# A change to a kernel

A Trainium2 kernel in raw Bass. Each change is traced through the code before it is run; then its result is given, and at the end why.

## The inputs

From the reference program:

~~~python
kernel_name = 'mk_recurrent_d2_jaxref_r8_8e7c6c'
~~~

The reference program's inputs, by name, type and shape:

~~~text
L0_attn_x: float32 [1, 2048, 128]
L0_attn_Wq: float32 [128, 128]
L0_attn_bq: float32 [128]
L0_attn_Wk: float32 [128, 128]
L0_attn_bk: float32 [128]
L0_attn_Wv: float32 [128, 128]
L0_attn_bv: float32 [128]
L0_ffn_Wqkv: float32 [384, 128]
L0_ffn_bqkv: float32 [384]
L0_ffn_Wo: float32 [128, 128]
L0_ffn_bo: float32 [128]
L0_ffn_g1: float32 [128]
L0_ffn_be1: float32 [128]
L0_ffn_g2: float32 [128]
L0_ffn_be2: float32 [128]
L0_ffn_Wg: float32 [8, 128]
L0_ffn_W1: float32 [8, 128, 512]
L0_ffn_b1: float32 [8, 512]
L0_ffn_W2: float32 [8, 512, 128]
L0_ffn_b2: float32 [8, 128]
L1_attn_W_qkv: float32 [128, 384]
L1_attn_W_out: float32 [128, 128]
L1_ffn_g1: float32 [128]
L1_ffn_g2: float32 [128]
L1_ffn_Wq: float32 [128, 128]
L1_ffn_Wkc: float32 [32, 128]
L1_ffn_Wvc: float32 [32, 128]
L1_ffn_Wo: float32 [128, 128]
L1_ffn_Wr: float32 [8, 128]
L1_ffn_expert_bias: float32 [8]
L1_ffn_sW1: float32 [128, 128]
L1_ffn_sW2: float32 [128, 128]
L1_ffn_sW3: float32 [128, 128]
L1_ffn_eW1: float32 [8, 128, 128]
L1_ffn_eW2: float32 [8, 128, 128]
L1_ffn_eW3: float32 [8, 128, 128]
~~~

## The kernel

This version passes the check below. Parts that the changes do not touch are left out, as marked.

~~~python
from contextlib import ExitStack
import concourse.bass as bass
from concourse import mybir
P = 128
T = 2048
NT = T // P
D = 128
F32 = mybir.dt.float32
F32R = mybir.dt.float32r
I32 = mybir.dt.int32
U32 = mybir.dt.uint32
ALU = mybir.AluOpType
ACT = mybir.ActivationFunctionType
AX = mybir.AxisListType
E0 = 8
F0 = 512
FC0 = F0 // P
GROUP = 4
WINDOWS = -(-(NT + E0 - 1) // GROUP) * GROUP
GROUPS = WINDOWS // GROUP
NEG = -1.0e30
CS = 64
# ... lines 23 to 26 left out
HG = 4
# ... lines 28 to 30 left out
HM = 4
# ... lines 32 to 44 left out
QUERY_SLOT = 9
TURN_SLOT = 13
E1 = 8
ES = E1 + 1
# ... lines 49 to 54 stand in the diff
    def __init__(self, tensor, size):
        self.tensor, self.size, self.at = tensor, size, 0
    def reset(self, at=0):
        self.at = at
# ... lines 59 to 69 left out
class Link:
    def __init__(self, engine, sem):
        self.engine, self.sem, self.n = engine, sem, 0
    def mark(self, ins):
        self.n += 1
        ins.then_inc(self.sem, 1)
    def wait(self):
        self.engine.wait_ge(self.sem, self.n)
    def __call__(self, ins):
        self.mark(ins)
        self.wait()
# ... lines 81 to 98 left out
def cuts(sizes):
    at, found = 0, []
    for n in sizes:
        found.append((at, at + n))
        at += n
    return found
def bass_recurrent_two_layers(nc, A, out):
    with ExitStack() as ctx:
        def sb(name, shape, dt=F32):
            return ctx.enter_context(nc.sbuf_tensor(name, shape, dt))
        def sem(name):
            return ctx.enter_context(nc.semaphore(name))
# ... lines 111 to 116 left out
        xn = sb("xn", [P, NT, D])
        xnT = sb("xnT", [P, T])
# ... lines 119 to 123 left out
        s0 = sb("s0", [P, NT, D])
        w0 = sb("w0", [P, 5 * D])
        cols0 = sb("cols0", [P, 3])
        rows0 = sb("rows0", [P, 6 * D])
        bv_row, bo_row, g1_row, be1_row, g2_row, be2_row = (rows0[:, n * D:(n + 1) * D] for n in range(6))
# ... lines 129 to 135 left out
        before = sb("before", [P, P])
# ... lines 137 to 141 left out
        stats = sb("stats", [P, NT, 6])
        mv = sb("mv", [P, NT, 2])
        vare = sb("vare", [P, NT])
# ... lines 145 to 154 stand in the diff
        scanmask = sb("scanmask", [P, E0, NT])
        cnt_i = sb("cnt_i", [P, E0], I32)
        pad = sb("pad", [P, E0])
        end = sb("end", [P, E0])
        base = sb("base", [P, E0])
        slot_f = sb("slot_f", [P, NT])
        slot = sb("slot", [P, NT], U32)
# ... lines 162 to 172 left out
        rinv = sb("rinv", [P, NT])
# ... lines 174 to 178 left out
        moe = vfT[:, :].rearrange("p (t d) -> p t d", t=NT)
# ... lines 180 to 189 left out
        shift = sb("shift", [P, NT])
        each_group = [slice(TG * g, TG * (g + 1)) for g in range(NG)]
# ... lines 192 to 248 left out
        s_x = [sem(f"s_x{g}") for g in range(NG)]
        s_w0 = sem("s_w0"); s_rows0 = sem("s_rows0"); s_wexp = sem("s_wexp")
        s_const = sem("s_const"); s_zero = sem("s_zero"); s_zeroed = sem("s_zeroed")
        dve_step = sem("dve_step"); pool_step = sem("pool_step"); act_step = sem("act_step")
        var_ready = [sem(f"var{n}_ready") for n in range(5)]
        rstd_ready = [sem(f"rstd{n}_ready") for n in range(5)]
# ... lines 255 to 260 stand in the diff
        xg_loaded = sem("xg_loaded"); xg_turned = sem("xg_turned"); xgT_ready = sem("xgT_ready")
        h_done = sem("h_done"); hb_ready = sem("hb_ready"); h_turned = sem("h_turned"); hT_ready = sem("hT_ready")
        o_done = sem("o_done"); og_ready = sem("og_ready"); og_stored = sem("og_stored")
        gathered = [sem(f"gathered{g}") for g in range(NG)]
        s_out = sem("s_out"); fin_ready = sem("fin_ready")
        s_w1 = sem("s_w1")
        zn_ready = sem("zn_ready"); z_ready = sem("z_ready"); g_ready = sem("g_ready"); x1_ready = sem("x1_ready")
# ... lines 268 to 285 left out
        def window_experts(engine, i):
            _, e = nc.values_load_multi_w_load_instructions(
                wexp[0:1, bass.ds(i * GROUP, GROUP)], engines=(engine,), min_val=0, max_val=E0 - 1,
                skip_runtime_bounds_check_because="wexp is a count of experts, and taken to at most E0 - 1")
            return e
        small = NT // 2
        scores_of = lambda i: ps[:, 4 + (2 * (i % 2) if i < small else 0):8, :].rearrange("p b c -> p (b c)")[:, 0:(i + 1) * P]
        prob_flat = prob.rearrange("p a b -> p (a b)")
        prob_of = lambda i: prob_flat[:, i % 4 * (T // 2):][:, 0:(i + 1) * P] if i < small else prob[:, i % 2, 0:(i + 1) * P]
# ... lines 295 to 321 stand in the diff
        def _(sp):
            for g, r in enumerate(each_group):
                sp.dma_start(x[:, r, :], A["x"].rearrange("(t p) d -> p t d", p=P)[:, r, :]).then_inc(s_x[g], 16)
            sp.dma_start(w0[:, :], A["w0"]).then_inc(s_w0, 16)
            sp.dma_start(cols0[:, :], A["cols0"]).then_inc(s_w0, 16)
            sp.dma_start(wgT[:, :], A["wgT"]).then_inc(s_w0, 16)
            sp.dma_start(rows0[:, :], A["rows0"].partition_broadcast(P)).then_inc(s_rows0, 16)
            sp.wait_ge(s_zero, 1)
            sp.dma_start(slots_in.rearrange("(w p) d -> p w d", p=P),
                         zeros[:, :].unsqueeze(1).broadcast_to([P, WINDOWS, D])).then_inc(s_zeroed, 16)
# ... lines 332 to 343 left out
            sp.dma_start(xg[:, :, :], rin[:, 0:GROUP, :]).then_inc(xg_loaded, 16)
            with sp.Fori(1, GROUPS) as i:
                sp.wait_ge(xg_turned, i)
                sp.dma_start(xg[:, :, :], rin[:, bass.ds(i * GROUP, GROUP), :]).then_inc(xg_loaded, 16)
                sp.wait_ge(og_ready, i * GROUP)
                sp.dma_start(rout[:, bass.ds((i - 1) * GROUP, GROUP), :], og[:, :, :]).then_inc(og_stored, 16)
            sp.wait_ge(og_ready, GROUPS * GROUP)
            sp.dma_start(rout[:, (GROUPS - 1) * GROUP:GROUPS * GROUP, :], og[:, :, :]).then_inc(og_stored, 16)
            sp.wait_ge(og_stored, 16 * GROUPS)
# ... lines 353 to 355 left out
            sp.wait_ge(x1_ready, NG)
# ... lines 357 to 367 left out
        def _(pool):
# ... lines 369 to 372 left out
            link.mark(pool.memset(causal[:, :], 0.0))
            link.mark(pool.memset(scanmask[:, :, :], 1.0))
            link(pool.memset(mhalf[:, :], -0.5))
            link.mark(pool.affine_select(out=ident[:, :], in_=ident[:, :], compare_op=ALU.not_equal, fill=1.0,
                                         base=0, pattern=[[-1, P]], channel_multiplier=1))
            link.mark(pool.affine_select(out=before[:, :], in_=before[:, :], compare_op=ALU.is_gt, fill=0.0,
                                         base=0, pattern=[[1, P]], channel_multiplier=-1))
# ... lines 380 to 386 stand in the diff
            link(pool.memset(ones[:, :], 1.0))
            pool.sem_inc(s_const, 1)
            def inverse_deviation(n, g, eps):
# ... lines 390 to 396 stand in the diff
                    link(pool.tensor_tensor(shift[:, r], mv[:, r, 0], rstd[:, r], ALU.mult))
                    pool.tensor_scalar(shift[:, r], shift[:, r], -1.0, None, ALU.mult).then_inc(rstd_ready[n], 1)
            def inverse_root(n, g, eps):
                r = each_group[g]
                pool.wait_ge(var_ready[n], TG * (g + 1))
                link(pool.tensor_tensor(msq[:, r], mv[:, r, 0], mv[:, r, 0], ALU.mult))
                link(pool.tensor_tensor(msq[:, r], msq[:, r], mv[:, r, 1], ALU.add))
                link(pool.tensor_scalar(vare[:, r], msq[:, r], eps, None, ALU.add))
# ... lines 405 to 410 stand in the diff
            for c in range(2):
                v_ = amask[CS * c:CS * (c + 1), :]
                link(pool.affine_select(out=v_, in_=v_, compare_op=ALU.is_ge, fill=MASKED / SC1,
                                             base=0, pattern=[[-1, CS]], channel_multiplier=1))
            for g in range(D // 32):
                m_ = mask4[32 * g:32 * (g + 1), :]
                link(pool.affine_select(out=m_, in_=m_, compare_op=ALU.is_ge, fill=0.0,
                                        base=0, pattern=[[-D1, HG]], channel_multiplier=1))
                link(pool.affine_select(out=m_, in_=m_, compare_op=ALU.is_ge, fill=0.0,
                                             base=D1 - 1, pattern=[[D1, HG]], channel_multiplier=-1))
            for h in range(2):
                hv = vmask[CS * h:CS * (h + 1), :].rearrange("p (n two d) -> p n two d", two=2, d=D1)
# ... lines 423 to 430 stand in the diff
            for t in range(NT):
                pool.indirect_dma_start(out=slots_in[:, :], out_offset=bass.IndirectOffsetOnAxis(ap=slot[:, t:t + 1], axis=0),
                                        in_=y[:, t, :], in_offset=None).then_inc(scattered, 16)
            pool.wait_ge(og_stored, 16 * GROUPS)
            def gather(g):
                for t in range(TG * g, TG * (g + 1)):
                    pool.indirect_dma_start(out=moe[:, t, :], out_offset=None, in_=slots_out[:, :],
                                            in_offset=bass.IndirectOffsetOnAxis(ap=slot[:, t:t + 1], axis=0)).then_inc(gathered[g], 16)
            gather(0)
            for step in range(1, NG + 3):
                if step < NG:
                    gather(step)
                if step - 1 < NG:
                    inverse_deviation(2, step - 1, 1e-5)
                if 0 <= step - 3 < NG:
                    inverse_deviation(3, step - 3, 1e-5)
            pool.wait_ge(rstd_ready[3], NG)
            link(pool.tensor_tensor(msq[:, :], mv[:, :, 1], rstd[:, :], ALU.mult))
            link(pool.tensor_tensor(msq[:, :], msq[:, :], rstd[:, :], ALU.mult))
            link(pool.tensor_scalar(msq[:, :], msq[:, :], 1e-6, None, ALU.add))
            pool.tensor_tensor(rstdq[:, :], msq[:, :], mhalf[:, :], ALU.pow).then_inc(rstdq_ready, 1)
            pool.wait_ge(s_w1, 80)
            pool.tensor_scalar(wmq, wmq, rg1_col[:, 0:1], None, ALU.mult).then_inc(wmq_ready, 1)
            pool.wait_ge(x1_ready, NG)
# ... lines 455 to 468 left out
            pool.tensor_tensor(vsum[:, :, :].rearrange("p t (h d) -> p (t h) d", d=D1),
                               vsum[:, :, :].rearrange("p t (h d) -> p (t h) d", d=D1),
                               sig[:, :, :].rearrange("p t h -> p (t h)").unsqueeze(2).broadcast_to([P, NT * H1, D1]),
                               ALU.mult).then_inc(cross_ready, 1)
# ... lines 473 to 506 left out
        def _(dve):
            link = Link(dve, dve_step)
            def variances(n, g, src):
                for t in range(TG * g, TG * (g + 1)):
                    link.mark(dve.bn_stats(stats[:, t, :], src[:, t, :]))
                link.wait()
                for t in range(TG * g, TG * (g + 1)):
                    dve.bn_aggr(mv[:, t, :], stats[:, t, :]).then_inc(var_ready[n], 1)
            def normalise(n, g, src, dst, ready=None):
                dve.wait_ge(var_ready[n], TG * (g + 1))
                dve.wait_ge(rstd_ready[n], g + 1)
                for t in range(TG * g, TG * (g + 1)):
                    ins = dve.tensor_scalar(dst[:, t, :], src[:, t, :], mv[:, t, 0:1], rstd[:, t:t + 1],
                                            ALU.subtract, ALU.mult)
                    if ready is None:
                        link.mark(ins)
                    else:
                        ins.then_inc(ready, 1)
                if ready is None:
                    link.wait()
            def drain(k, dst):
                dve.wait_ge(d_filled, k + 1)
                dve.tensor_copy(dst, bank(k % 2)[:, 0:dst.free_size()] if len(dst.shape) == 2 else bank(k % 2)).then_inc(d_drained, 1)
            for g in range(NG + 2):
                if g < NG:
                    dve.wait_ge(s_x[g], 16)
                    variances(0, g, x)
                if 0 <= g - 1 < NG:
# ... lines 535 to 558 stand in the diff
                k = attention_fill["logits", 0]
# ... lines 560 to 575 stand in the diff
                in_tile = bank(k % 2)[:, 0:NT * E0].rearrange("p (e t) -> p e t", e=E0)
                of_tile = bank(k % 2)[:, NT * E0:2 * NT * E0].rearrange("p (e t) -> p e t", e=E0)
                fl = lambda a: a[:, :, :].rearrange("p e t -> p (e t)")
                link(dve.tensor_tensor_scan(fl(upto), fl(scanmask), bank(k % 2)[:, NT * E0:2 * NT * E0], 0.0, ALU.mult, ALU.add))
                link(dve.tensor_tensor(rank[:, :, :], upto[:, :, :], of_tile, ALU.subtract))
                link(dve.tensor_tensor(rank[:, :, :], rank[:, :, :], in_tile, ALU.add))
                dve.sem_inc(d_drained, 1)
# ... lines 583 to 594 left out
                dve.tensor_scalar(wexp[:, :], wexp_f[:, :], float(E0 - 1), None, ALU.min).then_inc(wexp_ready, 1)
            def row_max(i):
# ... lines 597 to 599 left out
                link(dve.tensor_tensor(diag, diag, causal[:, :], ALU.add))
                link(dve.tensor_reduce(rmax[:, i:i + 1], s, AX.X, ALU.max))
                dve.tensor_scalar(nmax[:, i:i + 1], rmax[:, i:i + 1], -float(D) ** -0.5, None, ALU.mult).then_inc(nmax_ready, 1)
            def attention_out(i):
                k = attention_fill["values", i]
# ... lines 605 to 615 stand in the diff
                dve.wait_ge(xg_turned, i + 1)
                if not isinstance(i, int) or i > 0:
                    dve.wait_ge(h_done, i * GROUP)
                dve.tensor_copy(xgT[:, :, :], bank(0).rearrange("p (b d) -> p b d", b=GROUP)).then_inc(xgT_ready, 1)
            def mix(i, first=False, more=True):
                e = window_experts(mybir.EngineType.DVE, i)
                for b in range(GROUP):
                    dve.wait_ge(h_turned, i * GROUP + b + 1)
# ... lines 624 to 631 left out
                dve.wait_ge(o_done, i + 1)
                for b in range(GROUP):
                    dve.tensor_tensor(og[:, b, :], bank(1)[:, b * D:(b + 1) * D], b2_row[:, e[b], :], ALU.add).then_inc(og_ready, 1)
# ... lines 635 to 639 left out
            def experts_added(g):
                r = each_group[g]
                dve.wait_ge(gathered[g], 16 * TG)
                link(dve.tensor_tensor(moe[:, r, :], y[:, r, :], moe[:, r, :], ALU.add))
                variances(2, g, moe)
            def gate_inputs(g):
                r = each_group[g]
                dve.wait_ge(zn_ready, TG * (g + 1))
                link(dve.tensor_tensor(moe[:, r, :], moe[:, r, :], rows(g2_row, TG), ALU.mult))
                dve.tensor_tensor(moe[:, r, :], moe[:, r, :], rows(be2_row, TG), ALU.add).then_inc(z_ready, 1)
            def gated(g):
                r = each_group[g]
                dve.wait_ge(g_ready, g + 1)
                link(dve.tensor_tensor(moe[:, r, :], moe[:, r, :], s0[:, r, :], ALU.mult))
# ... lines 654 to 666 stand in the diff
            dve.wait_ge(d_drained, D_FILLS["xn1T"] + 4)
            link(dve.tensor_reduce(xsum[:, :], xnT[:, :].rearrange("p (c s) -> p c s", s=CS), AX.X, ALU.add))
            link(dve.tensor_scalar(xsum[:, :], xsum[:, :], 1.0 / CS, None, ALU.mult))
            link(dve.tensor_tensor_scan(xcum[:, :], ones[:, 0:NC], xsum[:, :], 0.0, ALU.mult, ALU.add))
            dve.tensor_tensor(xcum[:, :], xcum[:, :], xsum[:, :], ALU.subtract).then_inc(xsum_ready, 1)
            dve.wait_ge(mask_ready, 2)
            for g in range(8):
                k = D_FILLS["vdup"] + g
                dve.wait_ge(d_filled, k + 1)
# ... lines 676 to 680 left out
                ins.then_inc(d_drained, 1)
            dve.wait_ge(d_drained, D_FILLS["vdup"] + 8)
            dve.sem_inc(prep_ready, 1)
            def chunk_scores(i, parity):
# ... lines 685 to 694 left out
                dve.tensor_reduce(mx1[:, :], sm[:, parity, :, :], AX.X, ALU.max).then_inc(mx1_ready, 1)
# ... lines 696 to 698 left out
            def chunk_out(i, parity):
# ... lines 700 to 707 left out
                for r, pv in halves:
                    ot = o1[r, i, :] if isinstance(i, int) else o1[r, bass.ds(i, 1), :].rearrange("p o d -> p (o d)")
                    dve.tensor_tensor(ot.rearrange("p (n c d) -> p n c d", c=2, d=D1), pv[:, :, 0:2 * D1].rearrange("p n (c d) -> p n c d", c=2),
                                      rs1[r, :].rearrange("p (n c) -> p n c", c=2).unsqueeze(3).broadcast_to([CS, H1 // 2, 2, D1]),
                                      ALU.mult).then_inc(pv_free, 1)
            dve.sem_inc(pv_free, 4)
            def cross_scores():
                dve.wait_ge(sums_loaded, 64)
                for g in range(4):
                    k = D_FILLS["cross"] + g
                    dve.wait_ge(d_filled, k + 1)
# ... lines 719 to 784 left out
            def shared_out(i):
# ... lines 786 to 792 left out
                dst = at(om, i).rearrange("p (h d) -> p h d", h=HM)
# ... lines 794 to 866 left out
            def expert_rows(j, e):
# ... lines 868 to 871 left out
                dve.tensor_tensor(h1T[:, e % 2, :], sg[:, e % 2, :], bank(2 * (e % 2) + 1), ALU.mult).then_inc(h1T_ready, 1)
            def add_expert(j, e):
# ... lines 874 to 876 left out
                for t in range(q_):
# ... lines 878 to 881 left out
                    dve.scalar_tensor_tensor(out=a_, in0=bank(4 + e % 2)[:, t * P:(t + 1) * P], scalar=c_, in1=a_,
                                             op0=ALU.mult, op1=ALU.add).then_inc(e_read, 1)
            def finish(j):
                some = slice(j * (CH // P), (j + 1) * (CH // P)) if isinstance(j, int) else bass.ds(j * (CH // P), CH // P)
                dve.wait_ge(g1_ready, j + 1)
                dve.tensor_tensor(y[:, some, :], y[:, some, :], s0[:, some, :], ALU.mult).then_inc(prod_ready, 1)
                dve.wait_ge(prod_ready, j + 1)
                dve.tensor_tensor(y[:, some, :], y[:, some, :], x[:, some, :], ALU.add).then_inc(fin_ready, 1)
# ... lines 890 to 899 left out
            mixture(0)
            with dve.Fori(1, NCH) as j:
                mixture(j)
# ... lines 903 to 916 stand in the diff
                    act.wait_ge(d_filled, attention_fill["values", i - 2] + 1)
                elif i >= 4:
                    act.wait_ge(d_filled, attention_fill["values", i - 4] + 1)
                act.activation(prob_of(i), scores_of(i), ACT.Exp, bias=nmax[:, i:i + 1], scale=float(D) ** -0.5,
                               accum_out=rsum[:, i:i + 1]).then_inc(prob_ready, 1)
            turn = [A_FILLS["turn"]]
            def turned(i, blocks):
                for b in blocks:
                    k = turn[0]
                    n = min(4, i + 1 - b) * P
                    act.wait_ge(a_filled, k + 1)
# ... lines 928 to 965 stand in the diff
                act.wait_ge(d_drained, D_FILLS["xn1T"] + g + 1)
                act.activation(xtwice[:, n * g:n * (g + 1), :, :],
                               xnT[:, 512 * g:512 * (g + 1)].rearrange("p (n s) -> p n s", s=CS).unsqueeze(2).broadcast_to([P, n, 2, CS]),
                               ACT.Copy).then_inc(twice_ready, 1)
                k = A_FILLS["k1"] + g
                act.wait_ge(a_filled, k + 1)
# ... lines 972 to 974 left out
                ins.then_inc(a_drained, 1)
            for g in range(4):
                k = A_FILLS["q1"] + g
                act.wait_ge(a_filled, k + 1)
                act.activation(q1T[:, 512 * g:512 * (g + 1)], bank(2 + k % 2), ACT.Copy).then_inc(a_drained, 1)
            act.wait_ge(a_drained, A_FILLS["q1"] + 4)
            act.sem_inc(prep_ready, 1)
            k = A_FILLS["sums"]
            act.wait_ge(a_filled, k + 1)
            act.activation(kvs, bank(2 + k % 2)[0:NC, 0:2 * D], ACT.Copy).then_inc(sums_ready, 1)
            act.wait_ge(sums_ready, 1)
            act.sem_inc(a_drained, 1)
            def chunk_exponents(i, parity):
# ... lines 988 to 990 left out
                act.activation(pe1[:, parity, :, :], sm[:, parity, :, :], ACT.Exp, scale=SC1).then_inc(p_ready, 1)
            def chunk_turned(i):
                act.wait_ge(p_turned, i + 1)
                act.activation(p1T[:, :, :], ps[:, 2:4, :].rearrange("p b (n c) -> p (b n) c", c=P), ACT.Copy).then_inc(pT_ready, 1)
            def chunk_step(i, parity, first=False, more=True):
                if isinstance(i, int) and i == NT - 2:
                    act.wait_ge(crs_ready, 1)
                    act.activation(sig[:, :, :], sig[:, :, :], ACT.Exp, scale=-SC1).then_inc(sigexp_ready, 1)
# ... lines 999 to 1004 left out
            for g in range(8):
                k = A_FILLS["qkv"] + g
                act.wait_ge(a_filled, k + 1)
# ... lines 1008 to 1012 left out
                act.sem_inc(a_drained, 1)
            act.wait_ge(parts_ready, 1)
            act.activation(ka[:, :, 2 * DM:3 * DM], ka[:, :, 0:DM], ACT.Copy).then_inc(act_step, 1)
            act.activation(qa[:, :, :, DM:2 * DM], qa[:, :, :, 0:DM], ACT.Copy).then_inc(act_step, 1)
# ... lines 1017 to 1057 left out
            for e in range(ES):
                act.activation(eh[e], e13[:, e, :], ACT.Copy).then_inc(eh_ready, 1)
            for j in range(NCH):
                act.wait_ge(d_drained, D_FILLS["nx2T"] + j + 1)
                act.activation(xh[:, CH * j:CH * (j + 1)], xnT[:, CH * j:CH * (j + 1)], ACT.Copy).then_inc(xh_ready, 1)
            act.wait_ge(rx_ready, 1)
            act.activation(rw[:, :, :], lg1[:, :, :], ACT.Exp).then_inc(rexp_ready, 1)
            act.wait_ge(rx_ready, 2)
            act.activation(w12[:, 1, :], w12[:, 1, :], ACT.Exp).then_inc(rexp_ready, 1)
            def finish(j):
                some = slice(j * (CH // P), (j + 1) * (CH // P)) if isinstance(j, int) else bass.ds(j * (CH // P), CH // P)
                act.wait_ge(acc_ready, j + 1)
                act.activation(y[:, some, :], xn[:, some, :], ACT.Silu).then_inc(g1_ready, 1)
# ... lines 1071 to 1084 left out
        def _(pe):
            def d_fill(k):
                if k >= 2:
                    pe.wait_ge(d_drained, k - 1)
                return bank(k % 2)
            def a_fill(k):
                if k >= 2:
                    pe.wait_ge(a_drained, k - 1)
                return bank(2 + k % 2)
            pe.wait_ge(s_const, 1)
            def turn(k0, src, ready):
                for g in range(4):
                    o = d_fill(k0 + g)
                    for t in range(4 * g, 4 * g + 4):
                        if ready is not None:
                            pe.wait_ge(ready, t + 1)
                        ins = pe.transpose(o[:, P * (t % 4):P * (t % 4 + 1)], src[:, t, :], ident[:, :])
                    ins.then_inc(d_filled, 1)
            turn(D_FILLS["xnT"], xn, xn_ready)
            pe.wait_ge(s_w0, 48)
            W = dict(q=w0[:, 0:D], k=w0[:, D:2 * D], v=w0[:, 2 * D:3 * D], vf=w0[:, 3 * D:4 * D], o=w0[:, 4 * D:5 * D])
# ... lines 1106 to 1127 stand in the diff
            def logits(_):
                o = d_fill(attention_fill["logits", 0])
                pe.wait_ge(d_drained, attention_fill["turn_y", NG - 1] + 1)
                for t in range(NT):
                    ins = pe.matmul(o[:, E0 * t:E0 * (t + 1)], yT[:, P * t:P * (t + 1)], wgT[:, :], start=True, stop=True)
                ins.then_inc(d_filled, 1)
            def ranks(_):
                pe.wait_ge(onehot_ready, 1)
                o = d_fill(attention_fill["ranks", 0])
# ... lines 1137 to 1146 stand in the diff
                    pe.wait_ge(prob_ready, i - 1)
                for c in range(0, n, 512):
                    m = min(512, n - c)
                    ins = pe.matmul(scores_of(i)[:, c:c + m], qT[:, P * i:P * (i + 1)], kT[:, c:c + m], start=True, stop=True)
                ins.then_inc(score_done, 1)
            def turn_probs(i, b):
                k = turns[0]
                o = a_fill(k)
                if b == 0:
                    pe.wait_ge(prob_ready, i + 1)
                for j in range(b, min(b + 4, i + 1)):
                    ins = pe.transpose(o[:, P * (j - b):P * (j - b + 1)], prob_of(i)[:, P * j:P * (j + 1)], ident[:, :])
                ins.then_inc(a_filled, 1)
                turns[0] += 1
                return k
            def weigh(i, b, k, o):
                pe.wait_ge(a_drained, k + 1)
# ... lines 1164 to 1166 left out
                if b + 4 > i:
                    ins.then_inc(d_filled, 1)
            def values(i):
                o = d_fill(attention_fill["values", i])
                last = None
                for b in range(0, i + 1, 4):
                    k = turn_probs(i, b)
                    if last is not None:
# ... lines 1175 to 1187 stand in the diff
                    pe.wait_ge(xgT_ready, i)
                for b in range(GROUP):
                    ins = pe.transpose(bank(0)[:, b * D:(b + 1) * D], xg[:, b, :], ident[:, :])
                ins.then_inc(xg_turned, 1)
            def turn_hidden(i, b):
                pe.wait_ge(hb_ready, i * GROUP + b + 1)
                if b >= 2:
                    pe.wait_ge(hT_ready, i * GROUP + b - 1)
# ... lines 1196 to 1198 left out
            def second_products(i, b, e):
                pe.wait_ge(hT_ready, i * GROUP + b + 1)
# ... lines 1201 to 1204 left out
            def mix(i, first=False, more=True):
                e = window_experts(mybir.EngineType.PE, i)
                pe.wait_ge(xgT_ready, i + 1)
                if not first:
                    pe.wait_ge(og_ready, i * GROUP)
# ... lines 1210 to 1215 left out
                for b in range(GROUP):
                    ins = second_products(i, b, e)
                    if b + 2 < GROUP:
                        turn_hidden(i, b + 2)
                ins.then_inc(o_done, 1)
            turn_window_rows(0)
            mix(0, first=True)
# ... lines 1223 to 1228 stand in the diff
                    o = d_fill(k0 + g)
                    for t in range(4 * g, 4 * g + 4):
                        if ready is not None:
                            pe.wait_ge(ready, first + t + 1)
                        ins = pe.transpose(o[:, P * (t % 4):P * (t % 4 + 1)], src[:, t, :], ident[:, :])
                    ins.then_inc(d_filled, 1)
            turn1(D_FILLS["xn1T"], xn, xn_ready, NT)
            pe.wait_ge(d_drained, D_FILLS["xn1T"] + 4)
            for g in range(4):
                pe.matmul(a_fill(A_FILLS["k1"] + g), wk1, xnT[:, 512 * g:512 * (g + 1)], start=True, stop=True).then_inc(a_filled, 1)
                pe.wait_ge(twice_ready, g + 1)
                for u in (2 * g, 2 * g + 1):
# ... lines 1241 to 1244 left out
                    ins.then_inc(d_filled, 1)
            for g in range(4):
                pe.matmul(a_fill(A_FILLS["q1"] + g), wq1, xnT[:, 512 * g:512 * (g + 1)], start=True, stop=True).then_inc(a_filled, 1)
            pe.wait_ge(xsum_ready, 1)
            pe.matmul(a_fill(A_FILLS["sums"])[0:NC, 0:2 * D], xcum[:, :], wl1[:, D:3 * D], start=True, stop=True).then_inc(a_filled, 1)
            pe.wait_ge(a_drained, A_FILLS["sums"] + 1)
            def cross_products():
                for g in range(4):
# ... lines 1253 to 1255 left out
                    ins.then_inc(d_filled, 1)
# ... lines 1257 to 1433 left out
            def project(j, e):
                n_ = j * ES + e
                pe.wait_ge(h1T_ready, n_ + 1)
                if e >= 2 or not isinstance(j, int):
                    pe.wait_ge(e_read, (n_ - 1 + (e == 0)) * (CH // P))
                for t in range(CH // P):
                    ins = pe.matmul(bank(4 + e % 2)[:, t * P:(t + 1) * P], h1T[:, e % 2, t * P:(t + 1) * P], e2[:, e, :],
                                    start=True, stop=True)
                ins.then_inc(e_filled, 1)
# ... lines 1443 to 1452 left out
def layouts(np, i):
    c = np.ascontiguousarray
    a = {k: np.asarray(v) for k, v in i.items()}
    D_ = a["L0_attn_Wq"].shape[0]
    return dict(
        x=c(a["L0_attn_x"].reshape(-1, D_)),
        w0=c(np.concatenate([a["L0_attn_Wq"].T, a["L0_attn_Wk"].T, a["L0_attn_Wv"].T, a["L0_ffn_Wqkv"][2 * D_:].T, a["L0_ffn_Wo"].T], axis=1)),
        cols0=c(np.stack([a["L0_ffn_bqkv"][2 * D_:], a["L0_attn_bk"], a["L0_attn_bq"]], axis=1)),
# ... lines 1461 to 1486 left out
~~~

## The check

Each version is built for the chip and then run in the instruction-level simulator with its race detector on. The run must end, and the outputs must be finite and agree with the reference within bounds. A version can fail by a data race, a semaphore race, a deadlock, NaN or inf, wrong values, a read of memory that it has not written, or a refusal by the build. The simulator fills memory that was never written with NaN and refuses most reads of bytes that still belong to an earlier tile.

## Change 1, to the kernel above

~~~diff
--- before.py
+++ after.py
@@ -49,6 +49,7 @@
 CH = 512
 NCH = T // CH
 FINISH = 3
+EARLY = 9
 TG = 4
 NG = NT // TG
 class Region:
@@ -145,10 +146,8 @@
         mhalf = sb("mhalf", [P, NT])
         rstd = sb("rstd", [P, NT])
         lg = sb("lg", [P, NT, E0])
-        top = sb("top", [P, NT, 8])
-        topi = sb("topi", [P, NT, 8], U32)
-        expert = sb("expert", [P, NT])
-        iota_e = sb("iota_e", [P, E0, NT])
+        best = sb("best", [P, NT])
+        down_e = sb("down_e", [P, NT, E0])
         onehot = sb("onehot", [P, E0, NT])
         rank = sb("rank", [P, E0, NT])
         upto = sb("upto", [P, E0, NT])
@@ -255,6 +254,7 @@
         xn_ready = sem("xn_ready")
         d_filled = sem("d_filled"); d_drained = sem("d_drained")
         a_filled = sem("a_filled"); a_drained = sem("a_drained")
+        y0_ready = sem("y0_ready"); yn_ready = sem("yn_ready")
         y_ready = sem("y_ready"); onehot_ready = sem("onehot_ready")
         slot_ready = sem("slot_ready"); scattered = sem("scattered"); wexp_ready = sem("wexp_ready")
         score_done = sem("score_done"); nmax_ready = sem("nmax_ready"); prob_ready = sem("prob_ready")
@@ -295,27 +295,33 @@
         def bank(n):
             return ps[:, n, :]
         small = NT // 2
-        between = {("values", n): [("mha", n), ("norm", n - 1)] for n in range(NG)}
-        between["values", NG] = [("norm", NG - 1), ("turn_y", 0)]
-        between.update({("values", NG + g): [("turn_y", g)] for g in range(1, NG)})
-        between["values", 2 * NG] = [("logits", 0)]
-        between["values", 2 * NG + 2] = [("ranks", 0)]
-        attention_order = [("scores", 0), ("scores", 1)]
-        for i in range(NT):
-            if i + 2 < small:
-                attention_order.append(("scores", i + 2))
-            if small - 2 < i < NT - 1:
-                attention_order.append(("scores", i + 1))
-            attention_order.append(("values", i))
-            attention_order += [b for b in between.get(("values", i), []) if b[1] >= 0]
-        attention_fill = {stage: 2 * NG + n for n, stage in enumerate(
-            b for b in attention_order if b[0] in ("values", "mha", "turn_y", "logits", "ranks"))}
+        early_order = [("mha", 0), ("mha", 1), ("mha", 2), ("norm", 0), ("mha", 3), ("project", 0), ("norm", 1), ("norm", 2), ("norm", 3)]
+        early_order += [("turn_y", g) for g in range(NG)]
+        early_order += [("scores", 0), ("scores", 1), ("logits", 0), ("values", 0), ("scores", 2), ("values", 1), ("ranks", 0)]
+        for i in range(2, EARLY):
+            if i + 1 < EARLY:
+                early_order.append(("scores", i + 1))
+            early_order.append(("values", i))
+        after = {EARLY + 1: [("added", 0), ("added", 1)],
+                 EARLY + 2: [("added", 2), ("added", 3), ("scaled", 0), ("scaled", 1)],
+                 EARLY + 3: [("inputs", 0), ("inputs", 1), ("scaled", 2), ("scaled", 3)],
+                 EARLY + 4: [("inputs", 2), ("inputs", 3), ("gate", 0), ("gate", 1), ("gate", 2), ("gate", 3)],
+                 EARLY + 5: [("gated", 0), ("gated", 1), ("gated", 2), ("xn1", 0), ("xn1", 1), ("xn1", 2)],
+                 EARLY + 6: [("gated", 3), ("xn1", 3)]}
+        late_order = [("scores", EARLY)]
+        for i in range(EARLY, NT):
+            if i + 1 < NT:
+                late_order.append(("scores", i + 1))
+            late_order.append(("values", i))
+            late_order += after.get(i, [])
+        attention_fill = {stage: NG + n for n, stage in enumerate(
+            b for b in early_order + late_order if b[0] in ("values", "mha", "turn_y", "logits", "ranks"))}
         D_FILLS = dict(zip(
-            ("xnT", "v", "attention", "xn1T", "vdup", "cross",
+            ("xnT", "attention", "xn1T", "vdup", "cross",
              "o1T", "kaT", "omT", "mo", "nx2T", "lg1"),
-            (a for a, _ in cuts([4, 4, len(attention_fill), 4, 8, 4, 4, 4, 4, 4, 4, 1]))))
+            (a for a, _ in cuts([4, len(attention_fill), 4, 8, 4, 4, 4, 4, 4, 4, 1]))))
         A_FILLS = dict(zip(("proj", "turn", "k1", "q1", "sums", "qkv", "s1"),
-                           (a for a, _ in cuts([12, sum(i // 4 + 1 for i in range(NT)), 4, 4, 1, 8, 4]))))
+                           (a for a, _ in cuts([16, sum(i // 4 + 1 for i in range(NT)), 4, 4, 1, 8, 4]))))
         rows = lambda r, n: r.unsqueeze(1).broadcast_to([P, n, D])
         block = ctx.enter_context(nc.Block())
         @block.sync
@@ -380,7 +386,7 @@
             link.mark(pool.affine_select(out=causal[:, :], in_=causal[:, :], compare_op=ALU.is_ge, fill=NEG,
                                          base=0, pattern=[[-1, P]], channel_multiplier=1))
             link.mark(pool.memset(scanmask[:, :, 0:1], 0.0))
-            link.mark(pool.iota(iota_e[:, :, :], pattern=[[1, E0], [0, NT]], base=0, channel_multiplier=0,
+            link.mark(pool.iota(down_e[:, :, :], pattern=[[0, NT], [-1, E0]], base=E0, channel_multiplier=0,
                                 allow_small_or_imprecise_dtypes=True))
             link.mark(pool.iota(wstart[:, :, :], pattern=[[P, WINDOWS], [0, E0]], base=0, channel_multiplier=0,
                                 allow_small_or_imprecise_dtypes=True))
@@ -390,7 +396,7 @@
                 r = each_group[g]
                 pool.wait_ge(var_ready[n], TG * (g + 1))
                 link(pool.tensor_scalar(vare[:, r], mv[:, r, 1], eps, None, ALU.add))
-                if n < 2:
+                if n < 1:
                     pool.tensor_tensor(rstd[:, r], vare[:, r], mhalf[:, r], ALU.pow).then_inc(rstd_ready[n], 1)
                 else:
                     link(pool.tensor_tensor(rstd[:, r], vare[:, r], mhalf[:, r], ALU.pow))
@@ -405,6 +411,12 @@
                 pool.tensor_tensor(rstd[:, r], vare[:, r], mhalf[:, r], ALU.pow).then_inc(rstd_ready[n], 1)
             for g in range(NG):
                 inverse_deviation(0, g, 1e-5)
+            pool.wait_ge(s_rows0, 16)
+            for g, r in enumerate(each_group):
+                pool.wait_ge(xn_ready, TG * (g + 1))
+                pool.tensor_tensor(y[:, r, :], xn[:, r, :], rows(bo_row, TG), ALU.add).then_inc(y0_ready, 1)
+            for g in range(NG):
+                inverse_deviation(1, g, 1e-5)
             link.mark(pool.memset(amask[:, :], 0.0))
             link.mark(pool.memset(mask4[:, :], 1.0))
             link(pool.memset(vmask[:, :], 1.0))
@@ -423,8 +435,6 @@
                 link(pool.memset(hv[:, :, 1 - h, :], 0.0))
             link.wait()
             pool.sem_inc(mask_ready, 1)
-            for g in range(NG):
-                inverse_deviation(1, g, 1e-5)
             pool.wait_ge(slot_ready, 1)
             pool.wait_ge(y_ready, NT)
             pool.wait_ge(s_zeroed, 16)
@@ -535,24 +545,18 @@
                     normalise(0, g - 1, x, xn, xn_ready)
                 if g - 2 >= 0:
                     drain(D_FILLS["xnT"] + g - 2, xnT[:, 512 * (g - 2):512 * (g - 1)])
-            dve.wait_ge(xn_ready, NT)
             dve.wait_ge(s_rows0, 16)
-            for g in range(4):
-                k = D_FILLS["v"] + g
-                dve.wait_ge(d_filled, k + 1)
-                dve.tensor_tensor(v[:, 4 * g:4 * g + 4, :], bank(k % 2).rearrange("p (t d) -> p t d", t=4),
-                                  rows(bv_row, 4), ALU.add).then_inc(d_drained, 1)
-            link(dve.tensor_tensor(y[:, :, :], xn[:, :, :], rows(bo_row, NT), ALU.add))
             def residual(g):
                 k = attention_fill["mha", g]
                 dve.wait_ge(d_filled, k + 1)
+                dve.wait_ge(y0_ready, g + 1)
                 dve.tensor_tensor(y[:, each_group[g], :], bank(k % 2).rearrange("p (t d) -> p t d", t=TG),
                                   y[:, each_group[g], :], ALU.add).then_inc(d_drained, 1)
                 dve.wait_ge(d_drained, k + 1)
                 variances(1, g, y)
             def norm(g):
                 r = each_group[g]
-                normalise(1, g, y, y)
+                dve.wait_ge(yn_ready, TG * (g + 1))
                 link(dve.tensor_tensor(y[:, r, :], y[:, r, :], rows(g1_row, TG), ALU.mult))
                 dve.tensor_tensor(y[:, r, :], y[:, r, :], rows(be1_row, TG), ALU.add).then_inc(y_ready, TG)
             def router(_):
@@ -560,16 +564,13 @@
                 dve.wait_ge(d_filled, k + 1)
                 dve.tensor_copy(lg[:, :, :], bank(k % 2)[:, 0:NT * E0].rearrange("p (t e) -> p t e", t=NT)).then_inc(d_drained, 1)
                 dve.wait_ge(d_drained, k + 1)
-                for t in range(NT):
-                    link.mark(dve.max(top[:, t, :], lg[:, t, :]))
-                link.wait()
-                for t in range(NT):
-                    link.mark(dve.max_index(topi[:, t, :], top[:, t, :], lg[:, t, :]))
-                link.wait()
-                link(dve.tensor_copy(expert[:, :], topi[:, :, 0]))
                 dve.wait_ge(s_const, 1)
-                dve.tensor_tensor(onehot[:, :, :], iota_e[:, :, :], expert[:, :].unsqueeze(1).broadcast_to([P, E0, NT]),
-                                  ALU.is_equal).then_inc(onehot_ready, 1)
+                link(dve.tensor_reduce(best[:, :], lg[:, :, :], AX.X, ALU.max))
+                link(dve.tensor_tensor(lg[:, :, :], lg[:, :, :], best[:, :].unsqueeze(2).broadcast_to([P, NT, E0]), ALU.is_equal))
+                link(dve.tensor_tensor(lg[:, :, :], lg[:, :, :], down_e[:, :, :], ALU.mult))
+                link(dve.tensor_reduce(best[:, :], lg[:, :, :], AX.X, ALU.max))
+                dve.tensor_tensor(onehot[:, :, :].rearrange("p e t -> p t e"), down_e[:, :, :],
+                                  best[:, :].unsqueeze(2).broadcast_to([P, NT, E0]), ALU.is_equal).then_inc(onehot_ready, 1)
             def places(_):
                 k = attention_fill["ranks", 0]
                 dve.wait_ge(d_filled, k + 1)
@@ -605,11 +606,13 @@
                 dve.wait_ge(prob_ready, i + 1)
                 link(dve.reciprocal(rinv[:, i:i + 1], rsum[:, i:i + 1]))
                 dve.wait_ge(d_filled, k + 1)
-                dve.tensor_scalar(s0[:, i, :], bank(k % 2)[:, 0:D], rinv[:, i:i + 1], None, ALU.mult).then_inc(d_drained, 1)
+                dve.scalar_tensor_tensor(out=s0[:, i, :], in0=bank(k % 2)[:, 0:D], scalar=rinv[:, i:i + 1], in1=bv_row,
+                                         op0=ALU.mult, op1=ALU.add).then_inc(d_drained, 1)
             turned_y = lambda g: drain(attention_fill["turn_y", g], yT[:, 512 * g:512 * (g + 1)])
             steps = dict(scores=row_max, values=attention_out, mha=residual, norm=norm, turn_y=turned_y, logits=router, ranks=places)
-            for stage, i in attention_order:
-                steps[stage](i)
+            for stage, i in early_order:
+                if stage in steps:
+                    steps[stage](i)
             dve.wait_ge(s_wexp, 64)
             dve.wait_ge(wexp_ready, 1)
             def rows_turned(i):
@@ -654,13 +657,10 @@
                 dve.tensor_tensor(x[:, r, :], x[:, r, :], moe[:, r, :], ALU.add).then_inc(x1_ready, 1)
                 dve.wait_ge(x1_ready, g + 1)
                 variances(3, g, x)
-            for step in range(NG + 2):
-                if step < NG:
-                    experts_added(step)
-                if 0 <= step - 1 < NG:
-                    gate_inputs(step - 1)
-                if 0 <= step - 2:
-                    gated(step - 2)
+            steps = dict(scores=row_max, values=attention_out, added=experts_added, inputs=gate_inputs, gated=gated)
+            for stage, i in late_order:
+                if stage in steps:
+                    steps[stage](i)
             dve.wait_ge(xn_ready, 2 * NT)
             for g in range(4):
                 drain(D_FILLS["xn1T"] + g, xnT[:, 512 * g:512 * (g + 1)])
@@ -903,14 +903,32 @@
             finish(NCH - 1)
         @block.scalar
         def _(act):
+            act.preload_act_table(ACT.Exp)
             act.wait_ge(s_w0, 48)
             dst = [vfT, kT, qT]
-            for n in range(3):
+            def projected(n):
                 for g in range(4):
                     k = A_FILLS["proj"] + 4 * n + g
                     act.wait_ge(a_filled, k + 1)
-                    act.activation(dst[n][:, 512 * g:512 * (g + 1)], bank(2 + k % 2), ACT.Identity,
-                                   bias=cols0[:, n:n + 1], scale=1.0).then_inc(a_drained, 1)
+                    if n < 3:
+                        act.activation(dst[n][:, 512 * g:512 * (g + 1)], bank(2 + k % 2), ACT.Identity,
+                                       bias=cols0[:, n:n + 1], scale=1.0).then_inc(a_drained, 1)
+                    else:
+                        act.activation(v[:, 4 * g:4 * g + 4, :].rearrange("p t d -> p (t d)"), bank(2 + k % 2),
+                                       ACT.Copy).then_inc(a_drained, 1)
+            def normalise(n, g, src, dst, ready):
+                act.wait_ge(rstd_ready[n], g + 1)
+                for t in range(TG * g, TG * (g + 1)):
+                    act.activation(dst[:, t, :], src[:, t, :], ACT.Identity, bias=shift[:, t:t + 1],
+                                   scale=rstd[:, t:t + 1]).then_inc(ready, 1)
+            projected(0)
+            projected(1)
+            normalise(1, 0, y, y, yn_ready)
+            normalise(1, 1, y, y, yn_ready)
+            projected(2)
+            normalise(1, 2, y, y, yn_ready)
+            normalise(1, 3, y, y, yn_ready)
+            projected(3)
             def exponents(i):
                 act.wait_ge(nmax_ready, i + 1)
                 if i >= small:
@@ -928,38 +946,35 @@
                     act.activation(probT[:, k % 2, 0:n], bank(2 + k % 2)[:, 0:n], ACT.Copy).then_inc(a_drained, 1)
                     turn[0] += 1
             waiting = []
-            for stage, i in attention_order:
-                if stage == "scores":
-                    waiting.append(i)
-                    if i < 2:
-                        exponents(waiting.pop())
-                elif stage == "values":
-                    blocks = range(0, i + 1, 4)
-                    turned(i, blocks[:2])
-                    for n in waiting:
-                        exponents(n)
-                    waiting = []
-                    turned(i, blocks[2:])
+            def score(i):
+                waiting.append(i)
+                if i < 2 or i == EARLY:
+                    exponents(waiting.pop())
+            def value(i):
+                blocks = range(0, i + 1, 4)
+                turned(i, blocks[:2])
+                while waiting:
+                    exponents(waiting.pop(0))
+                turned(i, blocks[2:])
+            steps = dict(scores=score, values=value)
+            for stage, i in early_order:
+                if stage in steps:
+                    steps[stage](i)
             with act.Fori(0, GROUPS) as i:
                 for b in range(GROUP):
                     act.wait_ge(h_done, i * GROUP + b + 1)
                     act.activation(hb[:, b, :], bank(2 + b), ACT.Copy).then_inc(hb_ready, 1)
-            def normalise(n, g, src, dst, ready):
-                act.wait_ge(rstd_ready[n], g + 1)
-                for t in range(TG * g, TG * (g + 1)):
-                    act.activation(dst[:, t, :], src[:, t, :], ACT.Identity, bias=shift[:, t:t + 1],
-                                   scale=rstd[:, t:t + 1]).then_inc(ready, 1)
+            act.wait_ge(o_done, GROUPS)
             def gate(g):
                 r = each_group[g]
                 act.wait_ge(z_ready, g + 1)
                 act.activation(moe[:, r, :], moe[:, r, :], ACT.Silu).then_inc(g_ready, 1)
-            for step in range(NG + 2):
-                if step < NG:
-                    normalise(2, step, moe, moe, zn_ready)
-                if 0 <= step - 1 < NG:
-                    gate(step - 1)
-                if 0 <= step - 2:
-                    normalise(3, step - 2, x, xn, xn_ready)
+            steps = dict(scores=score, values=value, gate=gate,
+                         scaled=lambda g: normalise(2, g, moe, moe, zn_ready),
+                         xn1=lambda g: normalise(3, g, x, xn, xn_ready))
+            for stage, i in late_order:
+                if stage in steps:
+                    steps[stage](i)
             n = 512 // CS
             act.wait_ge(mask_ready, 2)
             for g in range(4):
@@ -1106,22 +1121,24 @@
             for g in range(4):
                 pe.wait_ge(d_drained, D_FILLS["xnT"] + g + 1)
                 pe.matmul(a_fill(g), W["vf"], xnT[:, 512 * g:512 * (g + 1)], start=True, stop=True).then_inc(a_filled, 1)
-            for g in range(4):
-                o = d_fill(D_FILLS["v"] + g)
-                for t in range(4 * g, 4 * g + 4):
-                    ins = pe.matmul(o[:, P * (t % 4):P * (t % 4 + 1)], xnT[:, P * t:P * (t + 1)], W["v"], start=True, stop=True)
-                ins.then_inc(d_filled, 1)
-            for n, w in ((4, W["k"]), (8, W["q"])):
+            def project(_):
+                for n, w in ((4, W["k"]), (8, W["q"])):
+                    for g in range(4):
+                        pe.matmul(a_fill(n + g), w, xnT[:, 512 * g:512 * (g + 1)], start=True, stop=True).then_inc(a_filled, 1)
                 for g in range(4):
-                    pe.matmul(a_fill(n + g), w, xnT[:, 512 * g:512 * (g + 1)], start=True, stop=True).then_inc(a_filled, 1)
+                    o = a_fill(12 + g)
+                    for t in range(4 * g, 4 * g + 4):
+                        ins = pe.matmul(o[:, P * (t % 4):P * (t % 4 + 1)], xnT[:, P * t:P * (t + 1)], W["v"], start=True, stop=True)
+                    ins.then_inc(a_filled, 1)
             def mha(g):
                 o = d_fill(attention_fill["mha", g])
+                pe.wait_ge(a_drained, g + 1)
                 for t in range(4 * g, 4 * g + 4):
                     ins = pe.matmul(o[:, P * (t % 4):P * (t % 4 + 1)], vfT[:, P * t:P * (t + 1)], W["o"], start=True, stop=True)
                 ins.then_inc(d_filled, 1)
             def turn_y(g):
                 o = d_fill(attention_fill["turn_y", g])
-                pe.wait_ge(y_ready, NT)
+                pe.wait_ge(y_ready, TG * (g + 1))
                 for t in range(4 * g, 4 * g + 4):
                     ins = pe.transpose(o[:, P * (t % 4):P * (t % 4 + 1)], y[:, t, :], ident[:, :])
                 ins.then_inc(d_filled, 1)
@@ -1137,10 +1154,11 @@
                 oh = onehot[:, :, :].rearrange("p e t -> p (e t)")
                 pe.matmul(o[:, 0:NT * E0], before[:, :], oh, start=True, stop=True)
                 pe.matmul(o[:, NT * E0:2 * NT * E0], ones[:, :], oh, start=True, stop=True).then_inc(d_filled, 1)
-            pe.wait_ge(a_drained, A_FILLS["turn"])
             turns = [A_FILLS["turn"]]
             def scores(i):
                 n = (i + 1) * P
+                if i == 0:
+                    pe.wait_ge(a_drained, A_FILLS["turn"])
                 if i >= small:
                     pe.wait_ge(prob_ready, i)
                 elif i >= 2:
@@ -1175,13 +1193,14 @@
                         weigh(i, *last, o)
                     last = (b, k)
                 weigh(i, *last, o)
-            steps = dict(scores=scores, values=values, mha=mha, norm=lambda g: None, turn_y=turn_y, logits=logits, ranks=ranks)
-            for stage, i in attention_order:
-                steps[stage](i)
+            steps = dict(scores=scores, values=values, mha=mha, project=project, turn_y=turn_y, logits=logits, ranks=ranks)
+            for stage, i in early_order:
+                if stage in steps:
+                    steps[stage](i)
             pe.wait_ge(wexp_ready, 1)
             pe.wait_ge(s_wexp, 64)
-            pe.wait_ge(d_drained, D_FILLS["attention"] + len(attention_fill))
-            pe.wait_ge(prob_ready, NT)
+            pe.wait_ge(d_drained, attention_fill["values", EARLY - 1] + 1)
+            pe.wait_ge(prob_ready, EARLY)
             def turn_window_rows(i):
                 pe.wait_ge(xg_loaded, i * 16 + 16)
                 if not isinstance(i, int) or i > 0:
@@ -1223,6 +1242,10 @@
             with pe.Fori(1, GROUPS - 1) as i:
                 mix(i)
             mix(GROUPS - 1, more=False)
+            pe.wait_ge(og_ready, GROUPS * GROUP)
+            for stage, i in late_order:
+                if stage in steps:
+                    steps[stage](i)
             pe.wait_ge(s_w1, 80)
             def turn1(k0, src, ready, first):
                 for g in range(4):
~~~

### Trace

1. Hunks in order.
- EARLY = 9 is added.
- `top`, `topi`, `expert` and `iota_e` go; `best` [P, NT] and `down_e` [P, NT, E0] come.
- Semaphores `y0_ready` and `yn_ready` are added.
- `attention_order` is split into `early_order` and `late_order`; the D "v" fills go; A "proj" grows from 12 to 16.
- Pool iota now fills `down_e`.
- `inverse_deviation` writes `shift` for n = 1.
- Pool computes `y = xn + bo_row`; `inverse_deviation(1, g)` moves ahead of the masks.
- DVE: the v drain goes, `residual` waits on `y0_ready`, `norm` waits on `yn_ready`, and the router is rewritten. `attention_out` adds `bv_row`, and the tail loop becomes `late_order`.
- ACT: `projected(3)` and `normalise(1, ...)` come in; the score/value steps are split; there is a wait on `o_done`; `late_order` holds scaled, gate and xn1.
- PE: `project`, finer waits in `mha` and `turn_y`, early steps before the mix and late steps after it.

2. Fill numbers. D: xnT 0-3, mha 4-7, turn_y 8-11, logits 12, values0 13, values1 14, ranks 15, values2..8 16-22, values9..15 23-29. That is 26 attention fills, starting at `NG + n` = 4, and `cuts([4, len(attention_fill), ...])` also gives attention = 4. A: vf 0-3, k 4-7, q 8-11, v 12-15, turn from 16. `a_fill(12 + g)` on PE meets `A_FILLS["proj"] + 4 * n + g` with n = 3 on ACT. They agree.

3. Does the early phase interlock? PE runs mha 0..3, then project. mha3 is fill 7 and needs d_drained >= 6: four xnT drains plus residuals 0 and 1. DVE's order is residual 0, 1, 2, then norm 0, so 6 is reached. norm(0) needs yn_ready >= 4, which ACT gives after `projected(1)`, which needs fills 4-7 of project. PE reaches project after mha3, so that is met. ACT's `normalise(1, 1)` needs rstd_ready[1] >= 2, from residual 1. `normalise(1, 3)` needs residual 3, after norm(0), whose yn_ready has already been given. PE's a_fill(10) needs a_drained 9, reached once ACT is past `normalise(1, 1)`. The early projections progress.

4. Are `y`, `rstd` and `shift` ordered? Pool writes y[r] after xn_ready TG*(g+1), and `residual` waits `y0_ready` g+1. ACT rewrites y[r] after rstd_ready[1], which follows var_ready[1], which follows the bn_stats reads through `link.wait()`. Pool's overwrite of rstd for n = 1 follows its own waits up to xn_ready 16, raised by the very instructions that read the old rstd. That closes it.

5. Router. down_e is 8, 7, ..., 1 over e. After `is_equal` and `mult`, the second max is 8 - (lowest tied e), and `onehot` is 1 exactly there. The output is viewed as `p t e`, shape [P, NT, E0], like both inputs. All operands are in SBUF. `dve.wait_ge(s_const, 1)` stands before the first read of `down_e`. Lines 583 to 594 are left out, so any further use of the removed names cannot be read.

6. Bias. Row sums of the normalised probabilities are 1, so adding `bv_row` after `rinv` equals adding it to v. The operation takes one tensor from PSUM and the other from SBUF, within the Trainium skill's PSUM rule of at most one PSUM tensor input on VectorE.

7. Early and late scores. PE scores(8) waits prob_ready 8. ACT runs exponents(7) inside value(6), after two turned blocks, and PE has issued values(6) already. Late: ACT runs `exponents(9)` at once because `i == EARLY`; PE scores(10) waits prob_ready 10, which that gives. value(9) then runs exponents(10), needing d_filled of values 8, already filled. Between the mix and the late steps PE waits `og_ready, GROUPS * GROUP`, covering the bank 1 reads. Aliases of prob, qT and kT, if any, sit in left-out lines.

8. The late tail depends on the Pool loop, which no hunk touches: `for step in range(1, NG + 3)`, with `gather(step)` if step < 4, `inverse_deviation(2, step - 1)`, then `inverse_deviation(3, step - 3)` if 0 <= step - 3. By hand:
- step 1: gather 1, inv(2,0)
- step 2: gather 2, inv(2,1)
- step 3: gather 3, inv(2,2), inv(3,0)
- step 4: inv(2,3), inv(3,1)
- step 5: inv(3,2)
- step 6: inv(3,3)

So on Pool's queue inv(3,0) stands before inv(2,3). Each begins with `pool.wait_ge(var_ready[n], TG * (g + 1))`, and that wait blocks everything behind it on the queue.

9. Does the new DVE/ACT order suit that? `late_order` after values: 10 has added 0, 1; 11 has added 2, 3, scaled 0, 1; 12 has inputs 0, 1, scaled 2, 3; 13 has inputs 2, 3, gate 0..3; 14 has gated 0, 1, 2 and xn1 0, 1, 2; 15 has gated 3 and xn1 3.
- Pool at step 3: inv(3,0) waits var_ready[3] >= 4. Only `variances(3, g, x)` inside `gated` raises var_ready[3], so gated(0) must run.
- gated(0) on DVE waits `g_ready` >= 1, from ACT gate(0). On DVE it also stands behind inputs(3), which waits zn_ready >= 16.
- ACT gate(0) stands behind scaled(3), which is `normalise(2, 3, ...)` with `act.wait_ge(rstd_ready[2], 4)`.
- rstd_ready[2] reaches 4 only through Pool's inv(2,3), at step 4, behind inv(3,0).

10. Could any other increment break the ring? rstd_ready[2] counts one for each of inv(2,0), inv(2,1), inv(2,2), and stops at 3. zn_ready stops at 12. The removed DVE loop ran gated(0) at step 2, after added(2) and inputs(1), needing only inv(2,1), so Pool's interleave fitted it. The new order asks for all four groups of n = 2 before the first group of n = 3. The ring is closed: Pool inv(3,0) -> DVE gated(0) -> ACT gate(0) -> ACT scaled(3) -> Pool inv(2,3) -> Pool inv(3,0).

11. Effects around the stall: ACT stops in scaled(3) after value(12), so exponents(14) never run. PE and DVE soon wait too. No timing choice avoids this, since every wait sits on an in-order queue.

12. Weighing. The early phase, fills, router and bias close on printed lines. Hidden aliases might add a race in late attention, but nothing printed shows one. The ring of steps 9 and 10 holds on every schedule, so the forecast is that the run stops in layer 0's tail, with Pool waiting on var_ready[3] and ACT on rstd_ready[2].

Verdict before the run: it deadlocks (chance of passing: 3 in 100).

### Result

The version deadlocked.

~~~text
DeadlockException: Deadlock detected!
simulate(): machine quiescent with 67 timeline(s) still parked — deadlock:
  core 0 I-102: parked on SemWait { wait: SyncWait { sync_type: semaphore, id: 179, ant_name: Some("sums_ready"), wait_mode: sem_ge_imm, wait_value: Some(1), wait_reg: None }, receive_overhead_ns: 0 }
  core 0 I-1741: parked on SemWait { wait: SyncWait { sync_type: semaphore, id: 124, ant_name: Some("d_filled"), wait_mode: sem_ge_imm, wait_value: Some(28), wait_reg: None }, receive_overhead_ns: 7 }
  core 0 I-3540: parked on SemWait { wait: SyncWait { sync_type: semaphore, id: 120, ant_name: Some("rstd2_ready"), wait_mode: sem_ge_imm, wait_value: Some(4), wait_reg: None }, receive_overhead_ns: 8 }
[cut]
~~~

## Trying a fix

Steps 9 and 10 found it: rstd2_ready's target 4 is ACT's scaled(3); d_filled 28 is values(13) on DVE. Pool must finish n = 2 before n = 3. Separately, gated(3) now reads s0 right after values(15), without a wait on d_drained. The message is cut.

~~~diff
--- before.py
+++ after.py
@@ -448,11 +448,11 @@
                                             in_offset=bass.IndirectOffsetOnAxis(ap=slot[:, t:t + 1], axis=0)).then_inc(gathered[g], 16)
             gather(0)
-            for step in range(1, NG + 3):
+            for step in range(1, NG + 4):
                 if step < NG:
                     gather(step)
                 if step - 1 < NG:
                     inverse_deviation(2, step - 1, 1e-5)
-                if 0 <= step - 3 < NG:
-                    inverse_deviation(3, step - 3, 1e-5)
+                if 0 <= step - 4 < NG:
+                    inverse_deviation(3, step - 4, 1e-5)
             pool.wait_ge(rstd_ready[3], NG)
             link(pool.tensor_tensor(msq[:, :], mv[:, :, 1], rstd[:, :], ALU.mult))
@@ -654,4 +654,5 @@
                 r = each_group[g]
                 dve.wait_ge(g_ready, g + 1)
+                dve.wait_ge(d_drained, attention_fill["values", TG * g + TG - 1] + 1)
                 link(dve.tensor_tensor(moe[:, r, :], moe[:, r, :], s0[:, r, :], ALU.mult))
                 dve.tensor_tensor(x[:, r, :], x[:, r, :], moe[:, r, :], ALU.add).then_inc(x1_ready, 1)
~~~

Pool now runs inv(2,3) and then inv(3,0) in step 4, and inv(3,3) in step 7, so scaled(3), gate(0) and gated(0) can follow in turn. The added wait counts to 30 for gated(3), raised by DVE's own earlier attention_out(15), so it cannot block. Left-out aliases of the late attention buffers, such as prob, qT, kT and v, remain the chief risk, since the deadlock stopped the run before the last blocks. Chance of passing: 76 in 100.

The patched version passed the check.

The pass confirms that the ring is gone; the patched version was not run on a chip. The Pool lines cure the deadlock and hold back nothing that could have run: `inverse_deviation(3, 0)` needs `gated(0)`, which in the new order needs `inverse_deviation(2, 3)`. The `d_drained` wait was not tested alone, so it is not proven. Regrouping `late_order` is another place to mend. The left-out aliases named in the forecast were a guess.

## Why change 1 failed

In-order queues decide the case: a wait may not stand ahead of the work that its own increment needs. This comes from the code. Before the change, the ACT and DVE loops reached `gated(0)` after needing only `inverse_deviation(2, 1)`, which protected the same Pool lines. A chip would hang too, since these are real semaphore waits in each engine's stream.

The trace in hindsight. The forecast was right; steps 8 to 10 decided it, and the message confirms the wait for `rstd_ready[2]` at 4. DVE stops at values 13, before `inputs(2)`, as its wait for `d_filled` at 28 shows.

False is step 12: "nothing printed shows one". The `s0` write in `attention_out` raises only `d_drained`, and PE's wait before fill 29 covers it to 28, so no `d_drained` wait ahead of `gated(3)` covers `s0` tiles 14 and 15 (29 and 30). After the tile 14 write stand `gated` 0 to 2, whose instructions DVE waits for. Between the tile 15 write and the read in `gated(3)` there is no DVE compute instruction and no wait on that write. The Trainium skill's VectorE page calls such a same-engine read-after-write unsafe.

Before the change, all values came before the window mix, and PE waited there for every attention drain. The race was not run; the patched version waits for it. Steps 5 and 7 left open points on omitted lines; the pass reports no fault there.

To carry over. When work is reordered on some engines of a multi-stage pipeline, compare the order of waits on every engine, those left unchanged included, with the new order; here Pool's n = 2 and n = 3 groups did not fit it. Also check that each same-engine read that now stands closer to its write still follows a wait that covers the write, be it on the write itself or on a later instruction of that engine.
